# A change to a kernel

A Trainium2 kernel in Tile for eight cores. Each change is traced through the code before it is run; then its result is given, and at the end why.

## The inputs

From the reference program:

~~~python
kernel_name = 'mk_macaron_d2_jaxref_r8_b50540'
~~~

The reference program's inputs, by name, type and shape, before any split over the cores:

~~~text
L0_attn_x: bfloat16 [4, 1024, 128]
L0_attn_w_q: bfloat16 [128, 128]
L0_attn_w_k: bfloat16 [128, 32]
L0_attn_w_v: bfloat16 [128, 32]
L0_attn_w_o: bfloat16 [128, 128]
L0_ffn_W_r: bfloat16 [128, 128]
L0_ffn_W_k: bfloat16 [128, 128]
L0_ffn_W_v: bfloat16 [128, 128]
L0_ffn_mu_r: bfloat16 [128]
L0_ffn_mu_k: bfloat16 [128]
L1_attn_W_in: bfloat16 [128, 128]
L1_attn_b_in: bfloat16 [128]
L1_attn_log_A: bfloat16 [128]
L1_attn_B_vec: bfloat16 [128]
L1_attn_C: bfloat16 [128, 128]
L1_attn_D: bfloat16 [128]
L1_ffn_gate_w: bfloat16 [8, 128]
L1_ffn_expert_gate: bfloat16 [8, 352, 128]
L1_ffn_expert_up: bfloat16 [8, 352, 128]
L1_ffn_expert_down: bfloat16 [8, 128, 352]
L1_ffn_shared_gate: bfloat16 [352, 128]
L1_ffn_shared_up: bfloat16 [352, 128]
L1_ffn_shared_down: bfloat16 [128, 352]
~~~

## The kernel

This version passes the check below. Parts that the changes do not touch are left out, as marked.

~~~python
import ml_dtypes
import numpy as np
from concourse import bass, mybir
F32 = mybir.dt.float32
F16 = mybir.dt.float16
BF16 = mybir.dt.bfloat16
I32 = mybir.dt.int32
ALU = mybir.AluOpType
ACT = mybir.ActivationFunctionType
AX = mybir.AxisListType
ENG = mybir.EngineType
GROUPS = [list(range(8))]
CS = (128, 128, 96)
KONE = 64.0
# ... lines 15 to 34 left out
def _run(gen):
    for _ in gen:
        pass
def _mix(main, chain, lead=0, per=1):
    for _ in range(lead):
        next(chain, None)
    for _ in main:
        for _ in range(per):
            next(chain, None)
    _run(chain)
def kernel(tc, ins, outs):
    nc = tc.nc
    x_in = ins["L0_attn_x"]
# ... lines 48 to 56 left out
    pid = nc.sync.partition_id()
    par = pid % 2
    own0 = par * 512
    COMPUTE = {ENG.PE, ENG.Activation, ENG.DVE, ENG.Pool}
    def tiles2(ap, hb):
        return ap[:, hb * 256:(hb + 1) * 256].rearrange("d (p t) -> d t p", t=2)
    def half(ap, n=2):
        return ap.rearrange("d (p t) -> d t p", t=n)
    def HS(hb):
        return slice(2 * hb, 2 * hb + 2)
    def CO(hb):
        return slice(256 * hb, 256 * hb + 256)
    with tc.sbuf_pool(name="cst", bufs=1) as C, tc.sbuf_pool(name="wk", bufs=2) as W:
        xa = C.tile([128, 4, 128], BF16, name="xa")
        xh = C.tile([1, 128], BF16, name="xh")
        core = C.tile([128, 16], F32, name="core")
        rope = C.tile([128, 4, 16], F32, name="rope")
        eyeh = C.tile([128, 128], F16, name="eyeh")
        eyeb = C.tile([128, 128], BF16, name="eyeb")
        osel = C.tile([128, 36], F32, name="osel")
        sel = C.tile([8, 1024], F16, name="sel")
        mus = C.tile([2, 128], BF16, name="mus")
        rows = C.tile([12, 128], BF16, name="rows")
        nat = C.tile([128, 5, 128], BF16, name="nat")
        wq = C.tile([128, 352], BF16, name="wq")
        wo = C.tile([128, 128], BF16, name="wo")
        gn = C.tile([88, 2, 4, 128], BF16, name="gn")
        un = C.tile([88, 2, 4, 128], BF16, name="un")
        dn = C.tile([128, 2, 352], BF16, name="dn")
        def tokens(t0):
            return bass.ds(own0 + t0, 256)
# ... lines 88 to 96 stand in the diff
        nc.sync.dma_start(out=core[:], in_=core_d[bass.ds(pid * 128, 128), :])
        nc.sync.dma_start(out=wq[:, 0:128], in_=ins["L0_attn_w_q"][:, :])
        nc.sync.dma_start(out=wq[:, 128:160], in_=ins["L0_attn_w_k"][:, :])
        nc.sync.dma_start(out=wq[:, 320:352], in_=ins["L0_attn_w_v"][:, :])
        for hb in range(2):
            nc.sync.dma_start(out=rope[:, HS(hb), :], in_=rope_d[tokens(256 * hb), :].rearrange("(p t) d -> p t d", t=2))
        for dst, ex in ((gn, "L1_ffn_expert_gate"), (un, "L1_ffn_expert_up")):
            nc.sync.dma_start(out=dst[:, 1, :, :], in_=ins[ex][bass.ds(pid, 1), :, :].rearrange("e (c p) d -> p (e c) d", p=88))
        nc.sync.dma_start(out=dn[:, 1, :], in_=ins["L1_ffn_expert_down"][bass.ds(pid, 1), :, :].rearrange("e p h -> p (e h)"))
        for dst, sh in ((gn, "L1_ffn_shared_gate"), (un, "L1_ffn_shared_up")):
# ... lines 107 to 111 left out
        nc.sync.dma_start(out=nat[:, 3, :], in_=ins["L1_attn_W_in"][:, :])
        nc.sync.dma_start(out=nat[:, 4, :], in_=ins["L1_attn_C"][:, :])
        w_in, w_c = nat[:, 3, :], nat[:, 4, :]
        neg = C.tile([128, 8], F32, name="neg")
        q_exp = C.tile([128, 4, 512], F16, name="q_exp")
# ... lines 117 to 129 stand in the diff
        omu = C.tile([128, 2], F32, name="omu")
        fw = C.tile([128, 4, 128], F16, name="fw")
# ... lines 132 to 143 stand in the diff
            ve = W.tile([128, n], F32, name="ve", tag="ve%d" % n)
            rs = W.tile([128, n], F32, name="rs", tag="rs%d" % n, bufs=3)
            R = slice(0, rows_)
            for i in range(n):
                nc.vector.bn_stats(out=st[R, i, :], in_=x[:, i, :])
            for i in range(n):
                nc.vector.bn_aggr(out=mv[R, i, :], in_=st[R, i, :])
            nc.vector.tensor_scalar(out=ve[R, :], in0=mv[R, :, 1], scalar1=1e-5, scalar2=None, op0=ALU.add)
            nc.gpsimd.tensor_tensor(out=rs[R, :], in0=ve[R, :], in1=neg[R, 0:n], op=ALU.pow)
            return mv, rs
# ... lines 154 to 193 stand in the diff
            nc.vector.scalar_tensor_tensor(out=xo.rearrange("p t d -> p (t d)"), in0=a[:], scalar=0.25, in1=x.rearrange("p t d -> p (t d)"), op0=ALU.mult, op1=ALU.add)
            yield
# ... lines 196 to 202 stand in the diff
        kvo = C.tile([128, 4, 64], F16, name="kvo")
        wsh = C.tile([128, 1088], BF16, name="wsh")
        wsend = C.tile([128, 1088], BF16, name="wsend")
        wall = C.tile([128, 8, 1088], BF16, name="wall")
        negA = C.tile([128, 1], F32, name="negA")
        bB = C.tile([128, 1], F32, name="bB")
        diagD = C.tile([128, 128], F16, name="diagD")
        zer = C.tile([128, 512], F32, name="zer")
# ... lines 211 to 303 stand in the diff
                    pg = alloc([128, 352], BF16, "pg")
                    for c in range(4):
# ... lines 306 to 342 stand in the diff
                for g in range(4):
                    for j in range(4):
                        sm = P.tile([128, 2, 512], F32, name="sm", tag="sm", bufs=2)
                        for h in range(2):
                            nc.tensor.matmul(sm[:, h, :], lhsT=qT[32 * g:32 * g + 32, i, j * 128:(j + 1) * 128], rhs=kT[32 * g:32 * g + 32, 4 * h:4 * h + 4, :].rearrange("p t k -> p (t k)"), start=True, stop=True, tile_position=(32 * g, 0))
                        nc.vector.reduce_max(out=nm[:, j, g:g + 1], in_=sm[:].rearrange("p h k -> p (h k)"), axis=AX.X)
                nc.vector.tensor_scalar(out=q_exp[:, i, :].rearrange("p (j g c) -> p j g c", j=4, g=4)[:, :, :, 8:9], in0=nm[:].unsqueeze(3), scalar1=-1.0 / KONE, scalar2=None, op0=ALU.mult)
            for i in range(4):
                pqt = P.tile([128, 512], F16, name="pqx", tag="pqx", bufs=2)
                for j in range(4):
                    nc.tensor.transpose(pqt[:, j * 128:(j + 1) * 128], q_exp[:, i, j * 128:(j + 1) * 128], eyeh[:])
                nc.vector.tensor_copy(out=qT[:, i, :], in_=pqt[:])
        def rest(guarded, M):
            x2 = M.tile([128, 4, 128], F32, name="x2")
# ... lines 357 to 363 stand in the diff
            hse = M.tile([128, 2], F32, name="hse")
            hl = M.tile([128, 512], F32, name="hl")
            hf = M.tile([128, 512], F16, name="hf")
            x5T = M.tile([128, 512], F16, name="x5T")
            def post(i, po, alloc):
                ob = W.tile([128, 512], F32, name="ob", tag="ob")
                nc.vector.tensor_copy(out=ob[:], in_=po[:])
                yield
                pot = alloc([128, 4, 36], F32, "pot")
                for j in range(4):
                    nc.tensor.matmul(pot[:, j, :], lhsT=ob[:, j * 128:(j + 1) * 128], rhs=osel[:], start=True, stop=True)
                    if j < 3:
                        yield
                potv = pot[:].rearrange("p j (g c) -> p g j c", g=4)
                rc = W.tile([128, 4, 4, 1], F32, name="rc", tag="rc")
                nc.vector.reciprocal(out=rc[:], in_=potv[:, :, :, 8:9])
                on = W.tile([128, 4, 4, 8], F16, name="on", tag="on")
                nc.vector.tensor_tensor(out=on[:], in0=potv[:, :, :, 0:8], in1=rc[:].to_broadcast([128, 4, 4, 8]), op=ALU.mult)
                if not guarded:
                    sm = W.tile([128, 4, 4, 1], F32, name="smc", tag="smc")
                    nc.vector.tensor_copy(out=sm[:], in_=potv[:, :, :, 8:9])
                yield
                pon = alloc([128, 128], F16, "pon")
                nc.tensor.transpose(pon[:], on[:].rearrange("p g j e -> p (g j e)"), eyeh[:])
                onT = W.tile([128, 128], F16, name="onT", tag="onT")
                nc.vector.tensor_copy(out=onT[:], in_=pon[:])
                yield
                pax = alloc([128, 128], F32, "pax")
                nc.tensor.matmul(pax[:], lhsT=onT[:], rhs=wo[:], start=True, stop=True)
                nc.vector.tensor_tensor(out=x2[:, i, :], in0=pax[:], in1=x1[:, i, :], op=ALU.add)
                if not guarded:
                    o1 = W.tile([128, 16], F32, name="o1", tag="o1")
                    o2 = W.tile([128, 16], F32, name="o2", tag="o2")
                    smv = sm[:].rearrange("p g j c -> p (g j c)")
                    nc.gpsimd.tensor_scalar(out=o1[:], in0=smv, scalar1=1e-30, scalar2=None, op0=ALU.is_ge)
                    nc.gpsimd.tensor_scalar(out=o2[:], in0=smv, scalar1=1e30, scalar2=None, op0=ALU.is_le)
                    nc.gpsimd.tensor_tensor(out=o1[:], in0=o1[:], in1=o2[:], op=ALU.mult)
                    nc.vector.tensor_reduce(out=okc[:, i:i + 1], in_=o1[:], op=ALU.min, axis=AX.X)
                yield
# ... lines 403 to 414 stand in the diff
                        (recv,) = cc.sems
                        cc.remote_dma_broadcast_einops(hal[:], hs[:], remote_sem=recv, repeat="R p f -> S p R f")
                        cc.wait_inc(recv, 16, acquire=[hal[:]])
                    yield
# ... lines 419 to 429 stand in the diff
                for i in range(2):
                    nc.vector.tensor_scalar(out=xc[:, i, :], in0=x[:, 2 * hb + i, :], scalar1=mv[:, i, 0:1], scalar2=None, op0=ALU.subtract)
                yield
# ... lines 433 to 436 left out
                for i in range(2):
                    nc.vector.scalar_tensor_tensor(out=lot[:, i, :], in0=xc[:, i, :], scalar=rs[:, i:i + 1], in1=hit[:, i, :], op0=ALU.mult, op1=ALU.subtract)
                hi = W.tile([128, 256], F16, name="hi", tag="hi")
                lo = W.tile([128, 256], F16, name="lo", tag="lo")
                xs = W.tile([128, 8, 256], F16, name="xs", tag="xs")
                st["hi"], st["xs"] = hi, xs
# ... lines 443 to 456 stand in the diff
                m8 = W.tile([128, 2, 8], F32, name="m8", tag="m8")
                lg = W.tile([128, 2, 8], F32, name="lg", tag="lg")
                nc.vector.tensor_copy(out=lg[:], in_=pl[:])
# ... lines 460 to 480 left out
                nc.vector.tensor_tensor(out=cb[:], in0=em[:], in1=zs[:].unsqueeze(2).to_broadcast([128, 2, 8]), op=ALU.mult)
                yield
                pc = alloc([8, 256], F16, "pc")
# ... lines 484 to 490 stand in the diff
                    pb = alloc([128, 2, 256], F32, "pb")
                    for k in range(2):
# ... lines 493 to 502 stand in the diff
                H = HS(hb)
                hi, xs = st["hi"], st["xs"]
                groups = []
                for e in range(9):
                    groups.append([(e, 0), (e, 1)])
# ... lines 508 to 512 left out
                hhs = {}
                def up(gi):
                    gr = groups[gi]
                    n, w = CS[gr[0][1]], 256 * len(gr)
                    pg = PG.tile([128, 512], F32, name="pgate", tag="g", bufs=2)
                    pu = PG.tile([128, 512], F32, name="pup", tag="u", bufs=3)
# ... lines 519 to 526 left out
                    for k, (e, c) in enumerate(gr):
                        if 1 <= e <= 2:
                            v = hh[0:n, k * 256:(k + 1) * 256]
                            nc.gpsimd.tensor_tensor(out=v, in0=v, in1=st["wb0"][0:n, e - 1, :], op=ALU.mult)
                    hhs[gi] = hh
                def down(gi):
# ... lines 533 to 539 stand in the diff
                for gi in range(G + D):
                    if gi < G:
                        up(gi)
                    if gi >= D:
                        down(gi - D)
                    yield
# ... lines 546 to 556 stand in the diff
            def ssm_state():
                nc.vector.tensor_copy(out=hse[:, 0:1], in_=hl[:, 511:512])
                nc.vector.tensor_reduce(out=hse[:, 1:2], in_=okc[:], op=ALU.min, axis=AX.X)
                with tc.collective(replica_groups=GROUPS, shared_outs=[hst[:]], sems=1) as cc:
                    (recv,) = cc.sems
                    cc.remote_dma_broadcast_einops(hst[:], hse[:], remote_sem=recv, repeat="R p f -> S p R f")
                    cc.wait_inc(recv, 16, acquire=[hst[:]])
                hj2 = W.tile([128, 8], F32, name="hj2")
                hin = W.tile([128, 1], F32, name="hin")
                nc.vector.scalar_tensor_tensor(out=hj2[:], in0=hst[:, :, 0], scalar=1.0, in1=core[:, 8:16], op0=ALU.mult, op1=ALU.mult, accum_out=hin[:])
                return hin
            def ssm_out(hb, hin, alloc):
                nc.vector.scalar_tensor_tensor(out=hf[:, CO(hb)], in0=Apw[:, CO(hb)], scalar=hin[:], in1=hl[:, CO(hb)], op0=ALU.mult, op1=ALU.add)
# ... lines 570 to 580 stand in the diff
            with tc.psum_pool(name="pa", bufs=1, reuse_waits="tile") as PA:
                def ba(shape, dt, name):
                    return PA.tile(shape, dt, name=name, tag="bk", bufs=2)
                def S(n):
                    i, kt = steps[n]
                    for hp in range(2):
                        sc[n, hp] = PA.tile([128, 2, 512], F32, name="s2", tag="s2", bufs=3)
# ... lines 588 to 590 left out
                def E(n):
                    for hp in range(2):
                        pe[n, hp] = W.tile([128, 2, 512], BF16, name="pe", tag="pe", bufs=6)
                        nc.scalar.activation(pe[n, hp][:], sc[n, hp][:], ACT.Exp, scale=scale)
                def AV(n):
                    i, kt = steps[n]
                    if kt == 0:
# ... lines 598 to 614 stand in the diff
                def chain(i, alloc):
                    yield from post(i, po[i], alloc)
# ... lines 617 to 655 stand in the diff
                _run(ssm_in(1, bm))
                hin = ssm_state()
                _run(ssm_out(0, hin, bm))
                _run(ssm_out(1, hin, bm))
                pa_, pb_ = moe_prep(x5, 0, bm, st2A), moe_prep(x5, 1, bm, st2B)
# ... lines 661 to 682 left out
                def emit(hb):
                    with tc.collective(replica_groups=GROUPS, shared_outs=[every[hb][:]], sems=1) as cc:
                        (recv,) = cc.sems
                        cc.remote_dma_broadcast_einops(every[hb][:], ob6[hb][:].rearrange("p t d -> p (t d)"), remote_sem=recv, repeat="R p f -> S p R f")
                        cc.wait_inc(recv, 16, acquire=[every[hb][:]])
                    for r in range(2):
                        eng = nc.sync if (hb == 0 or r == 0) else nc.scalar
# ... lines 690 to 703 left out
~~~

## The check

Each version is built for the chip and then run in the instruction-level simulator with its race detector on. The run must end, and the outputs must be finite and agree with the reference within bounds. A version can fail by a data race, a semaphore race, a deadlock, NaN or inf, wrong values, a read of memory that it has not written, or a refusal by the build. The simulator fills memory that was never written with NaN and refuses most reads of bytes that still belong to an earlier tile. Tile gives a tile its slot at its first write; tiles of one tag take their slots in the order in which the code first writes them, while other ready work may be reordered; a deadlock over slots is found when the kernel is built. The race detector takes semaphore waits and drains, with what follows from them, as order. Queue order serves between TensorE's matmuls and transposes, except in the row-tile case below; on another engine it does not order a compute instruction's write after an earlier compute instruction's read, whatever the distance. It also counts as data races, when nothing orders them, two engines on one PSUM bank and 32-partition quadrant, reads included; two matmuls from different row tiles of one tiling mode into one bank and quadrant; and two Pool instructions in which different Q7 cores both read or both write the same 16 partitions, the cores being counted from each operand's start partition. A wait on an engine's compute instruction covers its earlier compute instructions. Most reads of SBUF or PSUM bytes last written under another tensor's name are refused, padding included.

## Change 1, to the kernel above

~~~diff
--- before.py
+++ after.py
@@ -88,9 +88,9 @@
         nc.scalar.dma_start(out=eyeh[:], in_=eyeh_d[:, :])
         nc.scalar.dma_start(out=nat[:, 1, :], in_=ins["L0_ffn_W_k"][:, :])
         nc.scalar.dma_start(out=nat[:, 0, :], in_=ins["L0_ffn_W_r"][:, :])
+        nc.gpsimd.dma_start(out=xh[:], in_=x_in[0, 511:512, :])
         nc.gpsimd.dma_start(out=mus[0:1, :], in_=ins["L0_ffn_mu_r"][:].unsqueeze(0))
         nc.gpsimd.dma_start(out=mus[1:2, :], in_=ins["L0_ffn_mu_k"][:].unsqueeze(0))
-        nc.gpsimd.dma_start(out=xh[:], in_=x_in[0, 511:512, :])
         for hb in range(2):
             nc.sync.dma_start(out=xa[:, HS(hb), :], in_=x_in[0, tokens(256 * hb), :].rearrange("(p t) d -> p t d", t=2))
         nc.scalar.dma_start(out=nat[:, 2, :], in_=ins["L0_ffn_W_v"][:, :])
@@ -117,13 +117,6 @@
         k_exp = C.tile([128, 8, 128], F16, name="k_exp")
         v_aug = C.tile([128, 8, 4, 32], F16, name="v_aug")
         warm = C.tile([128, 1], F32, name="warm")
-        nc.vector.memset(neg[:], -0.5)
-        nc.scalar.activation(warm[:], neg[:, 0:1], ACT.Exp)
-        for t_ in (q_exp, k_exp, v_aug):
-            nc.vector.memset(t_[:], 0.0)
-        nc.vector.memset(k_exp[:].rearrange("p t (g c) -> p t g c", g=4)[:, :, :, 8:9], KONE)
-        nc.vector.memset(v_aug[:, :, :, 8:9], 1.0)
-        nc.vector.tensor_copy(out=eyeb[:], in_=eyeh[:])
         vecs = C.tile([128, 4], F32, name="vecs")
         gateT = C.tile([128, 8], BF16, name="gateT")
         mu = C.tile([128, 2], F32, name="mu")
@@ -132,12 +125,6 @@
         wv = C.tile([128, 128], BF16, name="wv")
         wsrc = wq[:, 0:160].rearrange("p (h two f) -> p h two f", two=2, f=4)
         wdst = wq[:, 160:320].rearrange("p (h two f) -> p h two f", two=2, f=4)
-        def weave(dst, src, eng=None):
-            o, i = dst.rearrange("d (p t) -> d p t", t=2), src.rearrange("d (t p) -> d p t", t=2)
-            if eng is None:
-                nc.vector.tensor_copy(out=o, in_=i)
-            else:
-                eng.copy(out=o, in_=i)
         def ln_stats(x, n, rows_=128):
             st = W.tile([128, n, 6], F32, name="st", tag="st%d" % n)
             mv = W.tile([128, n, 2], F32, name="mv", tag="mv%d" % n, bufs=3)
@@ -154,40 +141,39 @@
         def ln_apply(dst, x, mv, rs, n):
             for i in range(n):
                 nc.vector.tensor_scalar(out=dst[:, i, :], in0=x[:, i, :], scalar1=mv[:, i, 0:1], scalar2=rs[:, i:i + 1], op0=ALU.subtract, op1=ALU.mult)
-        def ln_T(x, dstT, alloc, eng=None):
+        def ln_T(x, dstT, alloc, swap=False):
             mv, rs = ln_stats(x, 2)
             yield
             xn = W.tile([128, 2, 128], F16, name="xn", tag="xn")
             ln_apply(xn, x, mv, rs, 2)
             pt = alloc([128, 256], F16, "pt")
             for i in range(2):
-                nc.tensor.transpose(pt[:, i * 128:(i + 1) * 128], xn[:, i, :], eyeh[:])
+                k = 1 - i if swap else i
+                nc.tensor.transpose(pt[:, k * 128:(k + 1) * 128], xn[:, i, :], eyeh[:])
             yield
-            weave(dstT, pt[:], eng)
+            nc.vector.tensor_copy(out=dstT, in_=pt[:])
             yield
-        def ffn0(xT, hb, x, xo, alloc):
-            c0 = 256 * hb
-            pk = alloc([128, 2, 256], F32, "pk")
-            nc.tensor.matmul(pk[:, 0, :], lhsT=fw[:, 2, :], rhs=xT[:, c0 + 1:c0 + 257], start=True, stop=False)
-            nc.tensor.matmul(pk[:, 0, :], lhsT=fw[:, 3, :], rhs=xT[:, c0:c0 + 256], start=False, stop=True)
+        def ffn0(xT, x, xo, alloc):
+            pk = alloc([128, 256], F32, "pk")
+            nc.tensor.matmul(pk[:], lhsT=fw[:, 2, :], rhs=xT[:, 1:257], start=True, stop=False)
+            nc.tensor.matmul(pk[:, 0:128], lhsT=fw[:, 3, :], rhs=xT[:, 129:257], start=False, stop=False)
+            nc.tensor.matmul(pk[:, 128:256], lhsT=fw[:, 3, :], rhs=xT[:, 0:128], start=False, stop=True)
+            ka = W.tile([128, 256], F16, name="ka", tag="ka")
             rk = W.tile([128, 256], F32, name="rk", tag="rk")
-            nc.scalar.activation(rk[:], pk[:, 0, :], ACT.Relu)
+            nc.vector.tensor_scalar(out=rk[:], in0=pk[:], scalar1=0.0, scalar2=None, op0=ALU.max)
+            nc.vector.tensor_tensor(out=ka[:], in0=rk[:], in1=rk[:], op=ALU.mult)
             yield
             pr_ = alloc([128, 256], F32, "pr")
-            cur, prv = tiles2(xT[:, 1:513], hb), tiles2(xT[:, 0:512], hb)
-            for i in range(2):
+            for i, (cur, prv) in enumerate(((129, 0), (1, 129))):
                 o = pr_[:, i * 128:(i + 1) * 128]
-                nc.tensor.matmul(o, lhsT=cur[:, i, :], rhs=fw[:, 0, :], start=True, stop=False)
-                nc.tensor.matmul(o, lhsT=prv[:, i, :], rhs=fw[:, 1, :], start=False, stop=True)
+                nc.tensor.matmul(o, lhsT=xT[:, cur:cur + 128], rhs=fw[:, 0, :], start=True, stop=False)
+                nc.tensor.matmul(o, lhsT=xT[:, prv:prv + 128], rhs=fw[:, 1, :], start=False, stop=True)
             th = W.tile([128, 256], F32, name="th", tag="th")
             nc.scalar.activation(th[:], pr_[:], ACT.Tanh, scale=0.5)
-            ka = W.tile([128, 256], F16, name="ka", tag="ka")
-            nc.vector.tensor_tensor(out=ka[:], in0=pk[:, 0, :], in1=rk[:], op=ALU.mult)
             yield
             pkv = alloc([128, 256], F32, "pkv")
-            kav = half(ka[:])
             for i in range(2):
-                nc.tensor.matmul(pkv[:, i * 128:(i + 1) * 128], lhsT=kav[:, i, :], rhs=wv[:], start=True, stop=True)
+                nc.tensor.matmul(pkv[:, i * 128:(i + 1) * 128], lhsT=ka[:, (1 - i) * 128:(2 - i) * 128], rhs=wv[:], start=True, stop=True)
             yield
             a = W.tile([128, 256], F32, name="fa", tag="fa")
             nc.vector.scalar_tensor_tensor(out=a[:], in0=th[:], scalar=1.0, in1=pkv[:], op0=ALU.add, op1=ALU.mult)
@@ -196,7 +182,7 @@
         x1 = C.tile([128, 4, 128], F32, name="x1")
         kT = C.tile([128, 8, 128], F16, name="kT")
         qT = C.tile([128, 4, 512], F16, name="qT")
-        xT = C.tile([128, 513], F16, name="xT")
+        xT = C.tile([128, 2, 258], F16, name="xT")
         xT2 = C.tile([128, 512], F16, name="xT2")
         kvs = C.tile([128, 4, 64], F16, name="kvs")
         kva = C.tile([128, 8, 256], F16, name="kva")
@@ -211,93 +197,52 @@
         Apw = C.tile([128, 512], F32, name="Apw")
         okc = C.tile([128, 4], F32, name="okc")
         flag = C.tile([1, 1], I32, name="flag")
-        with tc.psum_pool(name="pp", bufs=1) as P0, tc.manual_schedule(engines=COMPUTE):
-            def b0(shape, dt, name):
-                return P0.tile(shape, dt, name=name, tag="b0", bufs=8)
-            lnA = ln_T(xa[:, HS(0), :], xT[:, 1:257], b0)
-            lnB = ln_T(xa[:, HS(1), :], xT[:, 257:513], b0)
-            next(lnA)
-            pm = b0([128, 2], BF16, "pm")
-            nc.tensor.transpose(pm[:], mus[:], eyeb[0:2, 0:2])
-            pw = b0([128, 3, 128], BF16, "pw")
-            for i in (1, 0, 2):
-                nc.tensor.transpose(pw[:, i, :], nat[:, i, :], eyeb[:])
-            nc.vector.tensor_copy(out=mu[:], in_=pm[:])
-            nc.vector.tensor_scalar(out=omu[:], in0=mu[:], scalar1=-1.0, scalar2=1.0, op0=ALU.mult, op1=ALU.add)
-            for i in (1, 0):
-                nc.scalar.activation(fw[:, 2 * i, :], pw[:, i, :], ACT.Copy, scale=mu[:, i:i + 1])
-                nc.scalar.activation(fw[:, 2 * i + 1, :], pw[:, i, :], ACT.Copy, scale=omu[:, i:i + 1])
-            nc.scalar.copy(out=wv[:], in_=pw[:, 2, :])
-            mvh, rsh = ln_stats(xh[:].unsqueeze(1), 1, rows_=1)
-            next(lnB)
-            next(lnA)
-            rsm = W.tile([1, 1], F32, name="rsm")
-            nc.vector.tensor_tensor(out=rsm[:], in0=rsh[0:1, 0:1], in1=core[0:1, 0:1], op=ALU.mult)
-            xnh = W.tile([1, 128], F16, name="xnh")
-            nc.vector.tensor_scalar(out=xnh[:], in0=xh[:], scalar1=mvh[0:1, 0, 0:1], scalar2=rsm[:], op0=ALU.subtract, op1=ALU.mult)
-            pth = b0([128, 2], F16, "pth")
-            nc.tensor.transpose(pth[:, 0:1], xnh[:], eyeh[0:1, 0:1])
-            next(lnA)
-            nc.vector.tensor_copy(out=xT[:, 0:1], in_=pth[:, 0:1])
-            next(lnB)
-            nc.gpsimd.tensor_copy(out=wdst[:, :, 0, :], in_=wsrc[:, :, 1, :])
-            nc.gpsimd.tensor_copy(out=wdst[:, :, 1, :], in_=wsrc[:, :, 0, :])
-            for i, n in enumerate(["L1_attn_b_in", "L1_attn_log_A", "L1_attn_B_vec", "L1_attn_D"]):
-                nc.gpsimd.dma_start(out=rows[i:i + 1, :], in_=ins[n][:].unsqueeze(0))
-            nc.gpsimd.dma_start(out=rows[4:12, :], in_=ins["L1_ffn_gate_w"][:, :])
-            def front(hb):
-                H = HS(hb)
-                yield from ffn0(xT, hb, xa[:, H, :], x1[:, H, :], b0)
-                yield from ln_T(x1[:, H, :], xT2[:, CO(hb)], b0)
-                lv = tiles2(xT2, hb)
-                pq = {}
-                for i in range(2):
-                    pq[i] = b0([128, 352], F32, "pq")
-                    nc.tensor.matmul(pq[i][:], lhsT=lv[:, i, :], rhs=wq[:], start=True, stop=True)
-                yield
-                for i in range(2):
-                    t = 2 * hb + i
-                    p = pq[i]
-                    A = W.tile([128, 160], F32, name="rA", tag="rA")
-                    B = W.tile([128, 160], F32, name="rB", tag="rB")
-                    cosb = rope[:, t, 0:8].unsqueeze(1).to_broadcast([128, 20, 8])
-                    sinb = rope[:, t, 8:16].unsqueeze(1).to_broadcast([128, 20, 8])
-                    nc.vector.tensor_tensor(out=A[:].rearrange("p (h e) -> p h e", e=8), in0=p[:, 0:160].rearrange("p (h e) -> p h e", e=8), in1=cosb, op=ALU.mult)
-                    nc.vector.tensor_tensor(out=B[:].rearrange("p (h e) -> p h e", e=8), in0=p[:, 160:320].rearrange("p (h e) -> p h e", e=8), in1=sinb, op=ALU.mult)
-                    nc.scalar.copy(out=kvs[:, t, 32:64], in_=p[:, 320:352])
-                    nc.vector.tensor_tensor(out=kvs[:, t, 0:32], in0=A[:, 128:160], in1=B[:, 128:160], op=ALU.add)
-                    nc.gpsimd.tensor_copy(out=k_exp[:, t, :].rearrange("p (g c) -> p g c", g=4)[:, :, 0:8], in_=kvs[:, t, 0:32].rearrange("p (g e) -> p g e", g=4))
-                    qd = q_exp[:, t, :].rearrange("p (j g c) -> p g j c", j=4, g=4)[:, :, :, 0:8]
-                    nc.vector.tensor_tensor(out=qd, in0=A[:, 0:128].rearrange("p (g j e) -> p g j e", g=4, j=4), in1=B[:, 0:128].rearrange("p (g j e) -> p g j e", g=4, j=4), op=ALU.add)
-                    if i == 0:
-                        yield
-                pkt = b0([128, 256], F16, "pkt")
-                for i in range(2):
-                    nc.tensor.transpose(pkt[:, i * 128:(i + 1) * 128], k_exp[:, 2 * hb + i, :], eyeh[:])
-                nc.scalar.copy(out=kT[:, H, :], in_=pkt[:].rearrange("p (t k) -> p t k", t=2))
-                nc.gpsimd.tensor_copy(out=v_aug[:, H, :, 0:8], in_=kvs[:, H, 32:64].rearrange("p t (g e) -> p t g e", g=4))
-                yield
-                for i in range(2):
-                    pqt = b0([128, 512], F16, "pqt")
-                    for j in range(4):
-                        nc.tensor.transpose(pqt[:, j * 128:(j + 1) * 128], q_exp[:, 2 * hb + i, j * 128:(j + 1) * 128], eyeh[:])
-                    if i == 0:
-                        nc.vector.tensor_copy(out=qT[:, 2 * hb + i, :], in_=pqt[:])
-                    else:
-                        nc.scalar.copy(out=qT[:, 2 * hb + i, :], in_=pqt[:])
-                    yield
-            fA, fB = front(0), front(1)
-            next(fA)
-            next(fA)
-            next(lnB)
-            for _ in range(20):
-                next(fA, None)
-                next(fB, None)
-            with tc.collective(replica_groups=GROUPS, shared_outs=[kva[:]], sems=1) as cc:
-                (recv,) = cc.sems
-                cc.remote_dma_broadcast_einops(kva[:], kvs[:].rearrange("p t f -> p (t f)"), remote_sem=recv, repeat="R p f -> S p R f")
-                cc.wait_inc(recv, 16, acquire=[kva[:]])
-            nc.sync.dma_start(out=kvo[:].rearrange("p t f -> p (t f)"), in_=kva[:, bass.ds((pid // 2) * 2 + (1 - par), 1), :].rearrange("p r f -> p (r f)"))
+        def front(hb, alloc):
+            H = HS(hb)
+            yield from ffn0(xT[:, hb, 0:257], xa[:, H, :], x1[:, H, :], alloc)
+            yield from ln_T(x1[:, H, :], xT2[:, CO(hb)], alloc)
+            pq = {}
+            for i in range(2):
+                pq[i] = alloc([128, 352], F32, "pq")
+                nc.tensor.matmul(pq[i][:], lhsT=xT2[:, (2 * hb + i) * 128:(2 * hb + i + 1) * 128], rhs=wq[:], start=True, stop=True)
+                if hb:
+                    yield from qkv_tile(hb, i, pq[i])
+            if hb == 0:
+                yield
+                for i in range(2):
+                    yield from qkv_tile(hb, i, pq[i])
+        def qkv_tile(hb, i, p):
+            t = 2 * hb + i
+            A = W.tile([128, 160], F32, name="rA", tag="rA")
+            B = W.tile([128, 160], F32, name="rB", tag="rB")
+            cosb = rope[:, t, 0:8].unsqueeze(1).to_broadcast([128, 20, 8])
+            sinb = rope[:, t, 8:16].unsqueeze(1).to_broadcast([128, 20, 8])
+            nc.vector.tensor_tensor(out=A[:].rearrange("p (h e) -> p h e", e=8), in0=p[:, 0:160].rearrange("p (h e) -> p h e", e=8), in1=cosb, op=ALU.mult)
+            nc.vector.tensor_tensor(out=B[:].rearrange("p (h e) -> p h e", e=8), in0=p[:, 160:320].rearrange("p (h e) -> p h e", e=8), in1=sinb, op=ALU.mult)
+            if hb == 0:
+                nc.scalar.copy(out=kvs[:, t, 32:64], in_=p[:, 320:352])
+            else:
+                nc.vector.tensor_copy(out=kvs[:, t, 32:64], in_=p[:, 320:352])
+            nc.vector.tensor_tensor(out=kvs[:, t, 0:32], in0=A[:, 128:160], in1=B[:, 128:160], op=ALU.add)
+            nc.gpsimd.tensor_copy(out=k_exp[:, t, :].rearrange("p (g c) -> p g c", g=4)[:, :, 0:8], in_=kvs[:, t, 0:32].rearrange("p (g e) -> p g e", g=4))
+            nc.gpsimd.tensor_copy(out=v_aug[:, t, :, 0:8], in_=kvs[:, t, 32:64].rearrange("p (g e) -> p g e", g=4))
+            qd = q_exp[:, t, :].rearrange("p (j g c) -> p g j c", j=4, g=4)[:, :, :, 0:8]
+            nc.vector.tensor_tensor(out=qd, in0=A[:, 0:128].rearrange("p (g j e) -> p g j e", g=4, j=4), in1=B[:, 0:128].rearrange("p (g j e) -> p g j e", g=4, j=4), op=ALU.add)
+            yield
+        def keys(ts, alloc, eng):
+            pkt = alloc([128, 512], F16, "pkt")
+            for n, t in enumerate(ts):
+                nc.tensor.transpose(pkt[:, n * 128:(n + 1) * 128], k_exp[:, t, :], eyeh[:])
+            o, i_ = kT[:, ts[0]:ts[-1] + 1, :].rearrange("p t k -> p (t k)"), pkt[:, 0:128 * len(ts)]
+            if eng is nc.scalar:
+                eng.copy(out=o, in_=i_)
+            else:
+                eng.tensor_copy(out=o, in_=i_)
+        def queries(t, alloc):
+            pqt = alloc([128, 512], F16, "pqt")
+            for j in range(4):
+                nc.tensor.transpose(pqt[:, j * 128:(j + 1) * 128], q_exp[:, t, j * 128:(j + 1) * 128], eyeh[:])
+            nc.vector.tensor_copy(out=qT[:, t, :], in_=pqt[:])
         def w_own(alloc):
             for e, dst in ((1, wsend), (0, wsh)):
                 for k, src in ((0, gn), (1, un)):
@@ -306,37 +251,105 @@
                         nc.tensor.transpose(pg[:, c * 88:(c + 1) * 88], src[:, e, c, :], eyeb[0:88, 0:88])
                         if c == 1:
                             yield
-                    nc.vector.tensor_copy(out=dst[:, 352 * k:352 * k + 352], in_=pg[:])
+                    nc.scalar.copy(out=dst[:, 352 * k:352 * k + 352], in_=pg[:])
                     yield
                 pd = alloc([128, 3, 128], BF16, "pd")
                 for c in range(3):
                     nc.tensor.transpose(pd[0:CS[c], c, :], dn[:, e, c * 128:c * 128 + CS[c]], eyeb[:])
-                nc.vector.memset(dst[96:128, 960:1088], 0.0)
-                nc.vector.tensor_copy(out=dst[:, 704:960], in_=pd[:, 0:2, :].rearrange("p a b -> p (a b)"))
-                nc.vector.tensor_copy(out=dst[0:96, 960:1088], in_=pd[0:96, 2, :])
-                yield
-                if e == 1:
-                    with tc.collective(replica_groups=GROUPS, shared_outs=[wall[:]], sems=1) as cc:
-                        (recv,) = cc.sems
-                        cc.remote_dma_broadcast_einops(wall[:], wsend[:], remote_sem=recv, repeat="R p f -> S p R f")
-                        cc.wait_inc(recv, 16, acquire=[wall[:]])
-                    yield
+                nc.gpsimd.memset(dst[96:128, 960:1088], 0.0)
+                nc.scalar.copy(out=dst[:, 704:960], in_=pd[:, 0:2, :].rearrange("p a b -> p (a b)"))
+                nc.scalar.copy(out=dst[0:96, 960:1088], in_=pd[0:96, 2, :])
+                yield
+        MAN = tc.manual_schedule(engines=COMPUTE)
+        MAN.__enter__()
+        P0 = tc.psum_pool(name="pp", bufs=1)
+        P0v = P0.__enter__()
+        def b0(shape, dt, name):
+            return P0v.tile(shape, dt, name=name, tag="b0", bufs=8)
+        nc.vector.memset(neg[:], -0.5)
+        nc.scalar.activation(warm[:], neg[:, 0:1], ACT.Exp)
+        nc.vector.memset(k_exp[:], 0.0)
+        nc.vector.memset(k_exp[:].rearrange("p t (g c) -> p t g c", g=4)[:, :, :, 8:9], KONE)
+        nc.vector.memset(q_exp[:, 0:2, :], 0.0)
+        nc.vector.memset(v_aug[:], 0.0)
+        nc.vector.memset(v_aug[:, :, :, 8:9], 1.0)
+        nc.vector.tensor_copy(out=eyeb[:], in_=eyeh[:])
+        mvh, rsh = ln_stats(xh[:].unsqueeze(1), 1, rows_=1)
+        lnA = ln_T(xa[:, HS(0), :], xT[:, 0, 1:257], b0, swap=True)
+        lnB = ln_T(xa[:, HS(1), :], xT[:, 1, 1:257], b0, swap=True)
+        curf = [b0]
+        def af(shape, dt, name):
+            return curf[0](shape, dt, name)
+        fA, fB = front(0, af), front(1, af)
+        next(lnA)
+        pm = b0([128, 2], BF16, "pm")
+        nc.tensor.transpose(pm[:], mus[:], eyeb[0:2, 0:2])
+        pw = b0([128, 3, 128], BF16, "pw")
+        for i in (1, 0, 2):
+            nc.tensor.transpose(pw[:, i, :], nat[:, i, :], eyeb[:])
+        rsm = W.tile([1, 1], F32, name="rsm")
+        nc.vector.tensor_tensor(out=rsm[:], in0=rsh[0:1, 0:1], in1=core[0:1, 0:1], op=ALU.mult)
+        xnh = W.tile([1, 128], F16, name="xnh")
+        nc.vector.tensor_scalar(out=xnh[:], in0=xh[:], scalar1=mvh[0:1, 0, 0:1], scalar2=rsm[:], op0=ALU.subtract, op1=ALU.mult)
+        nc.vector.tensor_copy(out=mu[:], in_=pm[:])
+        nc.vector.tensor_scalar(out=omu[:], in0=mu[:], scalar1=-1.0, scalar2=1.0, op0=ALU.mult, op1=ALU.add)
+        for i in (1, 0):
+            nc.scalar.activation(fw[:, 2 * i, :], pw[:, i, :], ACT.Copy, scale=mu[:, i:i + 1])
+            nc.scalar.activation(fw[:, 2 * i + 1, :], pw[:, i, :], ACT.Copy, scale=omu[:, i:i + 1])
+        nc.scalar.copy(out=wv[:], in_=pw[:, 2, :])
+        pth = b0([128, 2], F16, "pth")
+        nc.tensor.transpose(pth[:, 0:1], xnh[:], eyeh[0:1, 0:1])
+        wo_ = w_own(b0)
+        def step(*gens):
+            for g_ in gens:
+                next(g_, None)
+        step(lnB, lnA)
+        nc.vector.tensor_copy(out=xT[:, 0, 0:1], in_=pth[:, 0:1])
+        step(lnA, lnB, fA, lnB)
+        nc.vector.tensor_copy(out=xT[:, 1, 0:1], in_=xT[:, 0, 128:129])
+        step(fA, fA, fA, fA)
+        nc.gpsimd.tensor_copy(out=wdst[:, :, 0, :], in_=wsrc[:, :, 1, :])
+        nc.gpsimd.tensor_copy(out=wdst[:, :, 1, :], in_=wsrc[:, :, 0, :])
+        step(fB, wo_, wo_, wo_, fA, fB, fB, fA, fA, fB, wo_, wo_, fA)
+        keys([0], b0, nc.scalar)
+        pqt0 = b0([128, 512], F16, "pqt")
+        for j in range(4):
+            nc.tensor.transpose(pqt0[:, j * 128:(j + 1) * 128], q_exp[:, 0, j * 128:(j + 1) * 128], eyeh[:])
+        step(fB)
+        nc.vector.tensor_copy(out=qT[:, 0, :], in_=pqt0[:])
+        step(fA)
+        keys([1], b0, nc.scalar)
+        nc.vector.memset(q_exp[:, 2:4, :], 0.0)
+        step(wo_, wo_, wo_, wo_, wo_, wo_, wo_)
+        for i, n in enumerate(["L1_attn_b_in", "L1_attn_log_A", "L1_attn_B_vec", "L1_attn_D"]):
+            nc.gpsimd.dma_start(out=rows[i:i + 1, :], in_=ins[n][:].unsqueeze(0))
+        nc.gpsimd.dma_start(out=rows[4:12, :], in_=ins["L1_ffn_gate_w"][:, :])
+        P0.__exit__(None, None, None)
+        def exchange():
+            with tc.collective(replica_groups=GROUPS, shared_outs=[kva[:]], sems=1) as cc:
+                (recv,) = cc.sems
+                cc.remote_dma_broadcast_einops(kva[:], kvs[:].rearrange("p t f -> p (t f)"), remote_sem=recv, repeat="R p f -> S p R f")
+                cc.wait_inc(recv, 16, acquire=[kva[:]])
+            nc.sync.dma_start(out=kvo[:].rearrange("p t f -> p (t f)"), in_=kva[:, bass.ds((pid // 2) * 2 + (1 - par), 1), :].rearrange("p r f -> p (r f)"))
+        def w_all():
+            with tc.collective(replica_groups=GROUPS, shared_outs=[wall[:]], sems=1) as cc:
+                (recv,) = cc.sems
+                cc.remote_dma_broadcast_einops(wall[:], wsend[:], remote_sem=recv, repeat="R p f -> S p R f")
+                cc.wait_inc(recv, 16, acquire=[wall[:]])
+        def vectors(alloc):
             pv = alloc([128, 12], BF16, "pv")
             nc.tensor.transpose(pv[:], rows[:], eyeb[0:12, 0:12])
             nc.vector.tensor_copy(out=vecs[:], in_=pv[:, 0:4])
             nc.vector.tensor_copy(out=gateT[:], in_=pv[:, 4:12])
-            yield
             nc.scalar.activation(negA[:], vecs[:, 1:2], ACT.Exp)
             nc.vector.tensor_scalar(out=negA[:], in0=negA[:], scalar1=-1.0, scalar2=None, op0=ALU.mult)
             nc.vector.tensor_tensor(out=bB[:], in0=vecs[:, 0:1], in1=vecs[:, 2:3], op=ALU.mult)
             nc.vector.tensor_scalar(out=diagD[:], in0=eyeh[:], scalar1=vecs[:, 3:4], scalar2=None, op0=ALU.mult)
             nc.vector.memset(zer[:], 0.0)
             nc.vector.tensor_tensor_scan(out=Apw[:], data0=negA[:].to_broadcast([128, 512]), data1=zer[:], initial=1.0, op0=ALU.mult, op1=ALU.add)
-            yield
         def wexp(e):
             return wsh if e == 0 else wall[:, e - 1, :]
         scale = float(1.0 / np.sqrt(np.float32(8.0)))
-        ORDER = (0, 3, 1, 2)
         def true_max(P):
             for i in range(4):
                 nm = W.tile([128, 4, 4], F32, name="nm", tag="nm")
@@ -357,7 +370,7 @@
             x3 = M.tile([128, 4, 128], F32, name="x3")
             x4 = M.tile([128, 4, 128], F32, name="x4")
             x5 = M.tile([128, 4, 128], F32, name="x5")
-            xT3 = M.tile([128, 514], F16, name="xT3")
+            xT3 = M.tile([128, 2, 258], F16, name="xT3")
             hal = M.tile([128, 8, 2], F16, name="hal")
             hs = M.tile([128, 2], F16, name="hs")
             hst = M.tile([128, 8, 2], F32, name="hst")
@@ -403,12 +416,14 @@
             def ln3(i, alloc):
                 mv, rs = ln_stats(x2[:, i:i + 1, :], 1)
                 yield
+                yield
                 xn = W.tile([128, 1, 128], F16, name="xn3", tag="xn3")
                 ln_apply(xn, x2[:, i:i + 1, :], mv, rs, 1)
                 pt = alloc([128, 128], F16, "pt3")
                 nc.tensor.transpose(pt[:], xn[:, 0, :], eyeh[:])
                 yield
-                nc.vector.tensor_copy(out=tiles2(xT3[:, 1:513], i // 2)[:, i % 2, :], in_=pt[:])
+                c0 = 1 if i % 2 else 129
+                nc.vector.tensor_copy(out=xT3[:, i // 2, c0:c0 + 128], in_=pt[:])
                 if i == 3:
                     nc.vector.tensor_copy(out=hs[:], in_=pt[:, 126:128])
                     with tc.collective(replica_groups=GROUPS, shared_outs=[hal[:]], sems=1) as cc:
@@ -419,11 +434,13 @@
                     hj = W.tile([128, 8], F32, name="hj")
                     hv = W.tile([128, 1], F32, name="hv")
                     nc.vector.scalar_tensor_tensor(out=hj[:], in0=hal[:, :, 1], scalar=1.0, in1=core[:, 8:16], op0=ALU.mult, op1=ALU.mult, accum_out=hv[:])
-                    nc.vector.tensor_copy(out=xT3[:, 0:1], in_=hv[:])
+                    nc.vector.tensor_copy(out=xT3[:, 0, 0:1], in_=hv[:])
                 yield
             def ffn_again(hb, alloc):
-                yield from ffn0(xT3[:, 0:513], hb, x2[:, HS(hb), :], x3[:, HS(hb), :], alloc)
-            def moe_prep(x, hb, alloc, st):
+                if hb:
+                    nc.vector.tensor_copy(out=xT3[:, 1, 0:1], in_=xT3[:, 0, 128:129])
+                yield from ffn0(xT3[:, hb, 0:257], x2[:, HS(hb), :], x3[:, HS(hb), :], alloc)
+            def moe_prep(x, hb, alloc, st, dve=False):
                 H = HS(hb)
                 mv, rs = ln_stats(x[:, H, :], 2)
                 xc = W.tile([128, 2, 128], F32, name="xc", tag="xc")
@@ -443,14 +460,14 @@
                 pt = alloc([128, 2, 256], F16, "ptm")
                 for i in range(2):
                     nc.tensor.transpose(pt[:, 0, i * 128:(i + 1) * 128], hit[:, i, :], eyeh[:])
-                weave(hi[:], pt[:, 0, :], nc.scalar)
+                nc.vector.tensor_copy(out=hi[:], in_=pt[:, 0, :])
                 yield
                 for i in range(2):
                     nc.tensor.transpose(pt[:, 1, i * 128:(i + 1) * 128], lot[:, i, :], eyeh[:])
-                weave(lo[:], pt[:, 1, :], nc.scalar)
+                nc.vector.tensor_copy(out=lo[:], in_=pt[:, 1, :])
                 yield
                 pl = alloc([128, 2, 8], F32, "pl")
-                hv_, lv_ = half(hi[:]), half(lo[:])
+                hv_, lv_ = hi[:].rearrange("d (t p) -> d t p", t=2), lo[:].rearrange("d (t p) -> d t p", t=2)
                 for i in range(2):
                     nc.tensor.matmul(pl[:, i, :], lhsT=hv_[:, i, :], rhs=gateT[:], start=True, stop=False)
                     nc.tensor.matmul(pl[:, i, :], lhsT=lv_[:, i, :], rhs=gateT[:], start=False, stop=True)
@@ -484,7 +501,7 @@
                 for i in range(2):
                     nc.tensor.transpose(pc[:, i * 128:(i + 1) * 128], cb[:, i, :], eyeh[:])
                 cT = W.tile([8, 256], F16, name="cT", tag="cT")
-                weave(cT[:], pc[:], nc.scalar)
+                nc.vector.tensor_copy(out=cT[:], in_=pc[:])
                 yield
                 st["wb"] = []
                 for e2 in range(4):
@@ -493,10 +510,13 @@
                         e = 2 * e2 + k
                         nc.tensor.matmul(pb[:, k, :], lhsT=sel[:, e * 128:(e + 1) * 128], rhs=cT[:], start=True, stop=True)
                     wb = W.tile([128, 2, 256], F16, name="wb", tag="wb0" if e2 == 0 else "wb", bufs=2)
-                    nc.scalar.copy(out=wb[:], in_=pb[:])
                     if e2 == 0:
+                        (nc.vector.tensor_copy if dve else nc.scalar.copy)(out=wb[:], in_=pb[:])
                         st["wb0"] = wb
+                    elif dve:
+                        nc.vector.tensor_tensor(out=xs[:, 2 * e2:2 * e2 + 2, :], in0=pb[:], in1=hi[:].unsqueeze(1).to_broadcast([128, 2, 256]), op=ALU.mult)
                     else:
+                        nc.scalar.copy(out=wb[:], in_=pb[:])
                         nc.gpsimd.tensor_tensor(out=xs[:, 2 * e2:2 * e2 + 2, :], in0=wb[:], in1=hi[:].unsqueeze(1).to_broadcast([128, 2, 256]), op=ALU.mult)
                     yield
             def moe_main(x, xo, hb, st, PG):
@@ -533,7 +553,7 @@
                     gr = groups[gi]
                     n = CS[gr[0][1]]
                     for k, (e, c) in enumerate(gr):
-                        hv = half(hhs[gi][0:n, k * 256:(k + 1) * 256])
+                        hv = hhs[gi][0:n, k * 256:(k + 1) * 256].rearrange("h (t p) -> h t p", t=2)
                         for t in range(2):
                             nc.tensor.matmul(pout[:, t, :], lhsT=hv[:, t, :], rhs=wexp(e)[0:n, 704 + c * 128:832 + c * 128], start=(gi == 0 and k == 0 and t == 0), stop=(gi == G - 1 and k == len(gr) - 1), skip_group_check=True)
                 D = 2
@@ -546,11 +566,11 @@
                 nc.vector.scalar_tensor_tensor(out=xo, in0=pout[:], scalar=0.5, in1=x[:, H, :], op0=ALU.mult, op1=ALU.add)
                 yield
             def ssm_in(hb, alloc):
-                yield from ln_T(x4[:, HS(hb), :], x5T[:, CO(hb)], alloc, nc.scalar)
+                yield from ln_T(x4[:, HS(hb), :], x5T[:, CO(hb)], alloc)
                 pu = alloc([128, 256], F32, "pssm")
                 nc.tensor.matmul(pu[:], lhsT=w_in, rhs=x5T[:, CO(hb)], start=True, stop=True)
                 bt = W.tile([128, 256], F32, name="bt", tag="bt")
-                nc.scalar.activation(bt[:], pu[:], ACT.Identity, scale=vecs[:, 2:3], bias=bB[:])
+                nc.scalar.activation(bt[:].rearrange("d (p t) -> d t p", t=2), pu[:].rearrange("d (t p) -> d t p", t=2), ACT.Identity, scale=vecs[:, 2:3], bias=bB[:])
                 yield
                 nc.vector.tensor_tensor_scan(out=hl[:, CO(hb)], data0=negA[:].to_broadcast([128, 256]), data1=bt[:], initial=(0.0 if hb == 0 else hl[:, 255:256]), op0=ALU.mult, op1=ALU.add)
                 yield
@@ -570,11 +590,13 @@
                 yield
                 py = alloc([128, 2, 128], F32, "py")
                 for i in range(2):
-                    nc.tensor.matmul(py[:, i, :], lhsT=tiles2(x5T, hb)[:, i, :], rhs=diagD[:], start=True, stop=False)
+                    nc.tensor.matmul(py[:, i, :], lhsT=x5T[:, (2 * hb + i) * 128:(2 * hb + i + 1) * 128], rhs=diagD[:], start=True, stop=False)
                     nc.tensor.matmul(py[:, i, :], lhsT=tiles2(hf, hb)[:, i, :], rhs=w_c, start=False, stop=True)
                 nc.vector.tensor_tensor(out=x5[:, HS(hb), :], in0=py[:], in1=x4[:, HS(hb), :], op=ALU.add)
                 yield
-            steps = [(i, kt) for i in ORDER for kt in range(8)]
+            steps = [(0, kt) for kt in range(4)] + [(3, kt) for kt in range(4)]
+            steps += [(i, kt) for i in (0, 3) for kt in range(4, 8)]
+            steps += [(i, kt) for i in (1, 2) for kt in range(8)]
             N = len(steps)
             sc, pe, po = {}, {}, {}
             stA, stB, st2A, st2B = {}, {}, {}, {}
@@ -598,17 +620,29 @@
                         po[i] = ba([128, 512], F32, "po")
                     for g in range(4):
                         nc.tensor.matmul(po[i][32 * g:32 * g + 32, :], lhsT=v_aug[:, kt, g, :], rhs=pe[n, g // 2][:, g % 2, :], start=(kt == 0), stop=(kt == 7))
-                def chain0():
-                    for _ in range(5):
-                        yield
+                def bs(shape, dt, name):
+                    return PA.tile(shape, dt, name=name, tag="s2", bufs=3)
+                def early():
+                    curf[0] = ba
+                    yield from fB
+                    keys([2, 3], ba, nc.vector)
+                    exchange()
+                    yield
+                    queries(3, ba)
+                    yield
+                    queries(2, ba)
+                    yield
+                    queries(1, ba)
+                    yield
+                    yield
+                    yield from other()
+                    w_all()
+                    yield
+                def other():
                     nc.gpsimd.tensor_copy(out=k_exp[:, 4:8, :].rearrange("p t (g c) -> p t g c", g=4)[:, :, :, 0:8], in_=kvo[:, :, 0:32].rearrange("p t (g e) -> p t g e", g=4))
                     nc.gpsimd.tensor_copy(out=v_aug[:, 4:8, :, 0:8], in_=kvo[:, :, 32:64].rearrange("p t (g e) -> p t g e", g=4))
-                    pko = ba([128, 512], F16, "pko")
-                    for i in range(4):
-                        nc.tensor.transpose(pko[:, i * 128:(i + 1) * 128], k_exp[:, 4 + i, :], eyeh[:])
-                    nc.vector.tensor_copy(out=kT[:, 4:8, :], in_=pko[:].rearrange("p (t k) -> p t k", t=4))
-                    yield
-                    yield from w_own(ba)
+                    keys([4, 5, 6, 7], bs, nc.vector)
+                    yield
                 cur = [ba]
                 def al(shape, dt, name):
                     return cur[0](shape, dt, name)
@@ -617,39 +651,55 @@
                     yield from ln3(i, alloc)
                     if i == 1:
                         yield from ffn_again(0, alloc)
-                        yield from moe_prep(x3, 0, alloc, stA)
-                fill = chain0() if not guarded else iter(())
-                with tc.manual_schedule(engines=COMPUTE):
+                        yield from moe_prep(x3, 0, alloc, stA, True)
+                    if i == 2:
+                        yield from ffn_again(1, alloc)
+                        yield from moe_prep(x3, 1, alloc, stB)
+                fills = [] if guarded else [early()]
+                def slot():
+                    while fills:
+                        try:
+                            next(fills[0])
+                            return
+                        except StopIteration:
+                            fills.pop(0)
+                def attend():
                     S(0)
                     for n in range(N):
                         E(n)
                         if n + 1 < N:
                             S(n + 1)
-                        next(fill, None)
+                        slot()
                         AV(n)
-                        next(fill, None)
-                        if n >= N - 8:
-                            next(fill, None)
-                        if steps[n][1] == 7 and n + 1 < N:
-                            _run(fill)
-                            fill = chain(steps[n][0], al)
-                obl = post(ORDER[-1], po[ORDER[-1]], al)
+                        slot()
+                        if n < 5 or 12 <= n < 24:
+                            slot()
+                        if n == 16 and not guarded:
+                            vectors(ba)
+                        i, kt = steps[n]
+                        if kt == 7:
+                            ch = chain(i, al)
+                            next(ch)
+                            if n + 1 < N:
+                                fills.append(ch)
+                            else:
+                                return ch
+                if guarded:
+                    with tc.manual_schedule(engines=COMPUTE):
+                        ch2 = attend()
+                else:
+                    ch2 = attend()
+                    MAN.__exit__(None, None, None)
+                nc.scalar.activation(warm[:], pe[N - 1, 1][:, 0, 0:1], ACT.Silu)
                 cur[0] = None
-                next(obl)
-                nc.scalar.activation(warm[:], neg[:, 0:1], ACT.Silu)
             with tc.psum_pool(name="pq_", bufs=1, reuse_waits="tile") as PG:
                 def bm(shape, dt, name):
                     return PG.tile(shape, dt, name=name, tag="m", bufs=2)
                 cur[0] = bm
-                def chain_b():
-                    yield from obl
-                    yield from ln3(2, bm)
-                    yield from ffn_again(1, bm)
-                    yield from moe_prep(x3, 1, bm, stB)
-                cb_ = chain_b()
-                for _ in fill:
-                    next(cb_, None)
-                _run(cb_)
+                while fills:
+                    slot()
+                    next(ch2, None)
+                _run(ch2)
                 _run(moe_main(x3, x4[:, HS(0), :], 0, stA, PG))
                 _run(ssm_in(0, bm))
                 _run(moe_main(x3, x4[:, HS(1), :], 1, stB, PG))
~~~

### Trace

1. The hunks in order.
 - The `xh` DMA moves ahead of the `mus` DMAs.
 - The memsets of `neg`, `q_exp`, `k_exp` and `v_aug` move later, and `weave` goes.
 - `ln_T` gains `swap`; `ffn0` uses a plain tile layout; `ka` is made on VectorE right after `pk`.
 - `xT` and `xT3` become `[128, 2, 258]`.
 - `front` is split into `qkv_tile`, `keys` and `queries`. `w_own` copies on ScalarE and loses its collective and its vector part.
 - One manual schedule now spans the front and the attention. `P0` (tag `b0`, 8 banks) closes before `PA`.
 - `exchange`, `w_all` and `vectors(alloc)` are new.
 - `ln3` gains a yield; `ffn_again` writes its own halo column; `moe_prep` gains `dve`.
 - `moe_main`, `ssm_in` and `ssm_out` follow the new layout.
 - `steps` interleaves query tiles 0 and 3, so `po[0]` and `po[3]` (tag `bk`, bufs 2) live together.
 - `early`, `other`, `slot` and `attend` replace `chain0` and the old loop.

2. Halo layout. With `swap=True`, tile 0 goes to columns 129 to 256 of `xT[:, hb, :]` and tile 1 to columns 1 to 128. Token `(p t)` with t=1 at p=127 sits in column 128, so `xT[:, 1, 0:1]` from `xT[:, 0, 128:129]` is the last token of the first half. In `ffn0`, odd tokens (columns 1:129) take their predecessor from 129:257, and even tokens (129:257) from 0:128. The three `pk` matmuls open with `start=True` over the whole 256 columns and then accumulate. The pairs `((129, 0), (1, 129))` agree, and so does `ka[:, (1 - i) * 128:...]`. This closes as correct. The scan order in `ssm_in` is restored by the two rearranges on `bt` and `pu`, and `ssm_out` uses `tiles2` only on `hf`. Correct.

3. Operands. `nc.gpsimd.memset(dst[96:128, 960:1088])` is in SBUF. The PSUM readers are on `nc.scalar` and `nc.vector`. The `dve` product reads one tensor from PSUM (`pb`) and one from SBUF (`hi`), within the limit of one PSUM tensor input that the Trainium skill's PSUM page gives for VectorE. Legal.

4. Front counts. `front(0)` yields 4 times in `ffn0`, 3 in `ln_T`, once after `pq`, and twice in the tiles: 10. `fA` is stepped 1 + 4 + 1 + 2 + 1 = 9 times before `keys([0], ...)`, so tile 0 is ready, and a tenth time before `keys([1], ...)`. Good. `w_own` yields 10 times and is stepped 5 + 7 = 12 times, so it ends before `P0` closes. `front(1)` yields 4 + 3 + 2 = 9 times; `fB` is stepped 4 + 1 = 5 times, so it stands after the statistics of `x1`.

5. `early`, one `next` at a time.
 - Next 1 is the `pt` transposes (`ba`), and 2 its copy.
 - 3 and 4 are `qkv_tile` for t=2 and t=3.
 - 5 ends `fB` and runs `keys([2, 3], ba, nc.vector)` and `exchange()`.
 - 6, 7 and 8 are `queries(3)`, `(2)` and `(1)`; 9 is empty.
 - 10 is `other()`; 11 finishes it and runs `w_all()`; 12 ends.

 `attend` gives three slots per n while `n < 5`: n=0 takes 1 to 3, n=1 takes 4 to 6, n=2 takes 7 to 9, n=3 takes 10 to 12.

6. Does a score step run ahead of its keys? At n=1 the order is `E(1)`, `S(2)`, slot (next 4), `AV(1)`, slot (next 5). `steps[2]` is `(0, 2)`, so `S(2)` takes key tile 2. `kT[:, 2, :]` is first written by `keys([2, 3], ...)` in next 5, which the code writes after `S(2)`. The matmul lines of `S` are left out, but `i, kt = steps[n]` and `v_aug[:, kt, g, :]` in `AV` make `kt` the key tile. On that reading, `S(2)` reads bytes that nothing has written. This would show only when the kernel is run. `S(4)`, for i=3, comes in n=3, after `queries(3)`, and `S(8)`, for kt=4, follows `other()`; those close.

7. Do `po[0]` and `po[3]` starve `ba`? `po[0]` is taken in `AV(0)` and `po[3]` in `AV(4)`. The last `ba` tile of `early` is in next 8, at n=2. `other()` uses `bs`. From n=4 to n=11 no `ba` tile other than `po[3]` and `po[0]` is written. Before that, `pt`, the two `pq`, `pkt` and the three `pqt` go one after another through the one free slot, each consumed before the next is asked for. This closes.

8. `chain(0)`. At n=11 (`(0, 7)`) `next(ch)` runs the `ob` copy, which releases `po[0]`. From n=12 there are three slots per n. `post` has 7 yields: `ob`, three inside the `pot` loop, then `on`, `onT`, `x2`. `ln3` has 4 for i=0. After the first, 10 remain: n=12 takes 2 to 4, n=13 takes 5 to 7, n=14 takes 8 to 10. At n=15 the first slot takes 11, and the second finds the end and pops it. All `ba` tiles of `chain(0)` are released by then, one at a time beside `po[3]`.

9. `chain(3)` and `vectors`. At n=15 (`(3, 7)`) `next(ch)` copies `po[3]` and the chain is appended. At n=16, `steps[16]` is `(1, 0)`:
 - the first slot allocates `pot` and issues its j=0 matmul: first `bk` slot;
 - `AV(16)` has kt=0, so `po[1] = ba(...)` is written: second `bk` slot;
 - the slot after it issues j=1, and the third slot (`12 <= n < 24`) j=2;
 - `if n == 16 and not guarded: vectors(ba)` then writes `pv` through `nc.tensor.transpose(pv[:], rows[:], ...)`: a third `bk` tile.

10. Can `pv` get a slot? The tag has `bufs=2`. `pot` is released only after its j=3 matmul and the VectorE reads `rc`, `on` and `smc`; those lines come in the first slot of n=17. `po[1]` is released only after `AV(23)` and its `ob` copy. Both need TensorE instructions that the code writes after the `pv` transpose.

11. Could TensorE go round it? The unguarded `attend()` runs before `MAN.__exit__`, and `COMPUTE` contains `ENG.PE`, so TensorE keeps the written order. Tiles of one tag are also first written in code order. The `pv` transpose waits for `pot`; the last `pot` matmul sits behind the `pv` transpose on the same queue. The cycle is closed and does not depend on timing. `bs` is not the allocator passed here, so the `s2` slots give no way out.

12. Remaining places. `pko` through `bs` at n=3 comes after `E(3)` has been written, with `sc[4, 0]` and `sc[4, 1]` held: two of three slots, so one is obtainable. The tail's `PG` uses `bm` only after `cur[0] = bm`, and `ch2` was left after `ob`, so it holds no `PA` tile. No further finding.

13. Ranking. Two faults stand. The `bk` cycle of steps 9 to 11 is certain and is met when the kernel is built. The early read of `kT[:, 2, :]` in step 6 would be met only in a run. The forecast is a deadlock over PSUM slots, with `pv` waiting for `pot` and `pot` queued behind `pv`.

Verdict before the run: it deadlocks (chance of passing: 4 in 100).

### Result

The version deadlocked.

~~~text
concourse.bass_interp.DeadlockException: Deadlock detected!
Tile pv_778 (needed by I-779, InstMatmult from kernel.py::341) is waiting for a slot of tag 'bk' of pool 'pa' (bufs=2); all of that tag's slots are held by po_771, pot_769.
If the tiles on a line above must be live at the same time, raise bufs= for their tag or give some of them another tag.
Core 0, ins I-780, InstTensorCopy from kernel.py::342 deadlocked waiting for instruction I-779, InstMatmult from kernel.py::341 to complete in instruction I-780
Core 0, ins I-781, InstTensorCopy from kernel.py::343 deadlocked waiting for instruction I-779, InstMatmult from kernel.py::341 to complete in instruction I-781
Core 0, ins I-781, InstTensorCopy from kernel.py::343 deadlocked waiting for instruction I-780, InstTensorCopy from kernel.py::342 to start in instruction I-781
Core 0, ins I-782, InstActivation from kernel.py::344 deadlocked waiting for instruction I-780, InstTensorCopy from kernel.py::342 to complete in instruction I-782
Core 0, ins I-783, InstTensorScalarPtr from kernel.py::345 deadlocked waiting for instruction I-782, InstActivation from kernel.py::344 to complete in instruction I-783
Core 0, ins I-783, InstTensorScalarPtr from kernel.py::345 deadlocked waiting for instruction I-781, InstTensorCopy from kernel.py::343 to start in instruction I-783
Core 0, ins I-784, InstTensorTensor from kernel.py::346 deadlocked waiting for instruction I-780, InstTensorCopy from kernel.py::342 to complete in instruction I-784
Core 0, ins I-784, InstTensorTensor from kernel.py::346 deadlocked waiting for instruction I-783, InstTensorScalarPtr from kernel.py::345 to start in instruction I-784
Core 0, ins I-785, InstTensorScalarPtr from kernel.py::347 deadlocked waiting for instruction I-780, InstTensorCopy from kernel.py::342 to complete in instruction I-785
Core 0, ins I-785, InstTensorScalarPtr from kernel.py::347 deadlo
~~~

## Trying a fix

Steps 9 to 11: `pv_778` waits while `po_771` and `pot_769` hold both `bk` slots; the cut message names I-779. `vectors` needs `bs`. Likely hidden: step 6's key read, the partition-96 Pool memset, and `ptm`, live when `PA` closes. Mended too.

~~~diff
--- before.py
+++ after.py
@@ -257,5 +257,5 @@
                 for c in range(3):
                     nc.tensor.transpose(pd[0:CS[c], c, :], dn[:, e, c * 128:c * 128 + CS[c]], eyeb[:])
-                nc.gpsimd.memset(dst[96:128, 960:1088], 0.0)
+                nc.gpsimd.memset(dst[:, 960:1088], 0.0)
                 nc.scalar.copy(out=dst[:, 704:960], in_=pd[:, 0:2, :].rearrange("p a b -> p (a b)"))
                 nc.scalar.copy(out=dst[0:96, 960:1088], in_=pd[0:96, 2, :])
@@ -321,5 +321,5 @@
         keys([1], b0, nc.scalar)
         nc.vector.memset(q_exp[:, 2:4, :], 0.0)
-        step(wo_, wo_, wo_, wo_, wo_, wo_, wo_)
+        step(wo_, wo_, wo_, wo_, wo_, wo_, wo_, fB, fB)
         for i, n in enumerate(["L1_attn_b_in", "L1_attn_log_A", "L1_attn_B_vec", "L1_attn_D"]):
             nc.gpsimd.dma_start(out=rows[i:i + 1, :], in_=ins[n][:].unsqueeze(0))
@@ -458,12 +458,13 @@
                 xs = W.tile([128, 8, 256], F16, name="xs", tag="xs")
                 st["hi"], st["xs"] = hi, xs
-                pt = alloc([128, 2, 256], F16, "ptm")
-                for i in range(2):
-                    nc.tensor.transpose(pt[:, 0, i * 128:(i + 1) * 128], hit[:, i, :], eyeh[:])
-                nc.vector.tensor_copy(out=hi[:], in_=pt[:, 0, :])
-                yield
-                for i in range(2):
-                    nc.tensor.transpose(pt[:, 1, i * 128:(i + 1) * 128], lot[:, i, :], eyeh[:])
-                nc.vector.tensor_copy(out=lo[:], in_=pt[:, 1, :])
+                pt = alloc([128, 256], F16, "ptm")
+                for i in range(2):
+                    nc.tensor.transpose(pt[:, i * 128:(i + 1) * 128], hit[:, i, :], eyeh[:])
+                nc.vector.tensor_copy(out=hi[:], in_=pt[:])
+                yield
+                pt = alloc([128, 256], F16, "ptm")
+                for i in range(2):
+                    nc.tensor.transpose(pt[:, i * 128:(i + 1) * 128], lot[:, i, :], eyeh[:])
+                nc.vector.tensor_copy(out=lo[:], in_=pt[:])
                 yield
                 pl = alloc([128, 2, 8], F32, "pl")
@@ -676,5 +677,5 @@
                             slot()
                         if n == 16 and not guarded:
-                            vectors(ba)
+                            vectors(bs)
                         i, kt = steps[n]
                         if kt == 7:
~~~

At n=16 only `sc[17, 0]` and `sc[17, 1]` hold `s2` slots, so `pv` gets the third. Two more `fB` steps bring `keys([2, 3])` into n=0, before `S(2)`. The memset starts at partition 0, and the later copy restores rows 0 to 95. The split `ptm` no longer crosses a yield. `other()` moves to n=2, where one `s2` slot is free. The main risk is another race or lifetime fault in the long manual schedule. Chance of passing: 66 in 100.

The patched version passed the check.

The run confirms that the patched version passes, but not on a chip. The `bs` call cures the deadlock. No hunk ran alone: the key read and the life of `ptm` were guesses at left-out lines, and neither they nor the `memset` hazard was shown. Two `fB` stages no longer interleave with attention, and `pv` borrows a score slot. By the slot count, `vectors` in `chain`, after `ln3` of tile 0, would find a `bk` slot too.

## Why change 1 failed

The deciding rule comes from the code and the message: with two slots and TensorE held to the written order, TensorE cannot write a third tile of the tag when the releases of both others need TensorE instructions that the code writes after it. Before the change `pv` stood inside `w_own(ba)`, which `fill` ran in sequence, so the chain's earlier tiles had been consumed and one slot beside `po` was enough.

On a chip. The build stops while the instructions are being ordered, so no program exists and nothing reaches a chip.

The trace in hindsight. The forecast was right; steps 9 to 11 decided it, and the message names the same three tiles.

Step 12 is false where it says "`pko` through `bs`": the new tile is `pkt`, made by `keys`. It also looks only at `ch2` for tiles still held when `PA` closes, and passes over the chain of tile 1, which is still in `fills`, inside `moe_prep`; whether it holds `ptm` there rests on left-out lines.

Step 6 rested on left-out lines of `S`; neither result settles it, since the build of the failing version stopped first and the patched version writes `keys([2, 3], ...)` before `S(2)`.

To carry over. When a helper that takes a PSUM tile is called at a fixed trip of an interleaved loop under a manual schedule, list the tiles of its tag live at that line and check that enough of their releases are written before the call to leave it a slot.
